# A change to a kernel

A Trainium2 kernel in raw Bass. Each change is traced through the code before it is run; then its result is given, and at the end why.

## The inputs

From the reference program:

~~~python
kernel_name = 'mk_gnn_resnorm_d2_gnn_r8_ee3a6b'
~~~

The reference program's inputs, by name, type and shape:

~~~text
x: float32 [6250, 512]
src: int32 [100000]
dst: int32 [100000]
L0_gnn_w_self: float32 [512, 512]
L0_gnn_w_neigh: float32 [512, 512]
L0_gnn_bias: float32 [512]
L0_gnn_gamma: float32 [512]
L0_gnn_beta: float32 [512]
L1_gnn_W_l: float32 [512, 512]
L1_gnn_b_l: float32 [512]
L1_gnn_W_r: float32 [512, 512]
L1_gnn_gamma: float32 [512]
L1_gnn_beta: float32 [512]
~~~

## The kernel

This version passes the check below. Lines that stand in the diff are not repeated here, as marked.

~~~python
from contextlib import ExitStack
# ... lines 2 to 7 stand in the diff
AX_X = mybir.AxisListType.X
N, E, D = 6250, 100000, 512
EPS = 1e-5
PN = 125
NT = N // PN
# ... lines 13 to 25 stand in the diff
    c = np.zeros((128, C_ALL), np.float32)
    p = np.arange(128)
    c[:, C_ID:C_ID + 128] = np.eye(128)
    c[:, C_IOTA:C_IOTA + 128] = p
    thr = np.where(p < HI, PN * p, PN * (p - HI + 1))
    c[:, C_THR:C_THR + 128] = thr
    c[:, C_TRI:C_TRI + 128] = p[None, :] < p[:, None]
    c[:, C_ONE:C_ONE + 128] = 1.0
    c[:, C_THRC] = thr
    c[:, C_BASE:C_BASE + NT] = PN * np.arange(NT)
    c[:, C_DUMP] = N + p
    c[:, C_EPS] = EPS
    return c
def wait(eng, sem, value):
    if not isinstance(value, int) or value > 0:
        eng.wait_ge(sem, value)
def hold(eng, sem, value, tick):
# ... lines 43 to 54 stand in the diff
            return ctx.enter_context(nc.sbuf_tensor(name, shape, dt))
        def pb(name, shape, dt=F32):
            return ctx.enter_context(nc.psum_tensor(name, shape, dt))
        def sem(name):
            return ctx.enter_context(nc.semaphore(name))
        cst = sb("cst", [128, C_ALL])
        w = sb("w", [128, 2, 2, KC, D])
        vec = sb("vec", [128, 6, D])
# ... lines 63 to 93 stand in the diff
        agg = sb("agg", [128, 2, D])
        aT = sb("aT", [128, 2, KC, 128])
        ext = sb("ext", [125, DX])
        cntm = sb("cntm", [128, 2])
        rcnt = sb("rcnt", [128, 2])
        rcall = sb("rcall", [128, NT])
        hb = sb("hb", [128, D])
        hn = sb("hn", [128, D])
        hg = sb("hg", [128, D])
        ha = sb("ha", [128, D])
        u = sb("u", [128, D])
        st = sb("st", [128, 2, 6])
        mv = sb("mv", [128, 2, 2])
        sd = sb("sd", [128, 3])
        rstd = sb("rstd", [128, 4])
        x1o = sb("x1o", [128, 2, D])
        hs = sb("hs", [128, D])
        h1o = sb("h1o", [128, 2, D])
        gi = sb("gi", [125, 2], I32)
        gf = sb("gf", [125, 1])
        grow = sb("grow", [125, DX])
        gold = sb("gold", [125, DX])
        same = sb("same", [125, 125])
# ... lines 117 to 123 stand in the diff
        psH = pb("psH", [128, 2, D])
        psS = pb("psS", [128, D])
        s_const, s_w, s_vec, s_dall = sem("s_const"), sem("s_w"), sem("s_vec"), sem("s_dall")
        s_pad, s_drow, s_tick, s_link = sem("s_pad"), sem("s_drow"), sem("s_tick"), sem("s_link")
        s_before, s_rowi, s_startc, s_falls, s_flagr, s_flag = [sem("s_" + n) for n in ("before", "rowi", "startc", "falls", "flagr", "flag")]
        s_pcount, s_pstart, s_pfalls, s_pflag = [sem("s_p" + n) for n in ("count", "start", "falls", "flag")]
        s_win = [sem(f"s_win{k}") for k in range(2)]
        s_idx = sem("s_idx")
# ... lines 132 to 137 stand in the diff
        s_cnt, s_rc, s_rca = sem("s_cnt"), sem("s_rc"), sem("s_rca")
        s_agg, s_at, s_aT = sem("s_agg"), sem("s_at"), sem("s_aT")
        s_ext, s_extu = sem("s_ext"), sem("s_extu")
        s_h = sem("s_h")
        s_hb, s_st, s_mv, s_rs, s_hn, s_hg, s_ha, s_u = [sem("s_" + n) for n in ("hb", "st", "mv", "rs", "hn", "hg", "ha", "u")]
        s_st2, s_mv2, s_rs2, s_x1, s_v1, s_rs3, s_hs, s_h1 = [sem("s_" + n) for n in ("st2", "mv2", "rs2", "x1", "v1", "rs3", "hs", "h1")]
        s_sd, s_sd2, s_sd3 = sem("s_sd"), sem("s_sd2"), sem("s_sd3")
        s_stx = [sem(f"s_stx{k}") for k in range(2)]
        s_sth = [sem(f"s_sth{k}") for k in range(2)]
        s_base, s_extz, s_zero, s_gi, s_gr, s_gf, s_gd, s_same, s_gs, s_gnew, s_gto, s_gout, s_gone = [
            sem("s_" + n) for n in ("base", "extz", "zero", "gi", "gr", "gf", "gd", "same", "gs", "gnew", "gto", "gout", "gone")]
        s_gstep = sem("s_gstep")
        block = ctx.enter_context(nc.Block())
        table = [x, h1]
        T = NT
        @block.sync
        def _(sp):
            sp.dma_start(cst[:, :], consts).then_inc(s_const, 16)
            sp.dma_start(dall[:, 0:ER], dst.rearrange("(p e) -> p e", p=125)).then_inc(s_dall, 16)
            sp.wait_ge(s_pad, 1)
            with nc.allow_non_contiguous_dma(reason="one column of the next row's first edges"):
                sp.dma_start(dall[0:124, ER:ER + 1],
                             dst.rearrange("(p e) -> p e", p=125)[1:125, 0:1]).then_inc(s_dall, 16)
            sp.dma_start(vec[:, :, :], vecs.rearrange("p (v d) -> p v d", v=6)).then_inc(s_vec, 16)
            sp.dma_start(w[:, :, :, :, :].rearrange("p l s c d -> p (l s c d)"), wT).then_inc(s_w, 16)
            sp.wait_ge(s_flag, 1)
            flag = sp.value_load(flagi[0:1, 0:1], min_val=0, max_val=1)
            def load_window(t, k, j):
                hold(sp, s_win[k], 32 * j, s_tick)
                at = sp.value_load(starti[0:1, bass.ds(t, 1)], min_val=0, max_val=E - CAP)
                sp.dma_start(wsrc[:, bass.ds(t * CH, CH)],
# ... lines 169 to 174 stand in the diff
                    hold(sp, s_xt, t + L * T - 1, s_tick)
                    sp.dma_start(xs[0:PN, k, :], table[L][bass.ds(t * PN, PN), :]).then_inc(s_xs[k], 16)
                    if L == 1:
# ... lines 178 to 184 stand in the diff
                        sp.dma_start(ext[:, :], sums[bass.ds(t * PN, PN), :]).then_inc(s_ext, 16)
                def store(t, k, j):
                    hold(sp, s_x1, t + L * T + 1, s_tick)
                    sp.dma_start((x1 if L == 0 else out)[bass.ds(t * PN, PN), :], x1o[0:PN, k, :]).then_inc(s_stx[k], 16)
                    if L == 0:
                        hold(sp, s_h1, t + 1, s_tick)
                        sp.dma_start(h1[bass.ds(t * PN, PN), :], h1o[0:PN, k, :]).then_inc(s_sth[k], 16)
                if L == 1:
                    for k in range(2):
                        sp.wait_ge(s_sth[k], 16 * (NT // 2))
                        sp.wait_ge(s_stx[k], 16 * (NT // 2))
                with sp.If(flag):
                    if L == 0:
                        sp.wait_ge(s_extz, 1)
                    else:
                        sp.wait_ge(s_ext, 16 * NT)
                        sp.wait_ge(s_extz, 2)
                    with sp.Fori(0, NT + 1) as i:
                        sp.dma_start(sums[bass.ds(i * PN, PN), :], ext[:, :]).then_inc(s_zero, 16)
                        hold(sp, s_zero, 16 * (i + 1 + L * (NT + 1)), s_tick)
                    with sp.Fori(0, GT) as g:
                        sp.dma_start(gi[:, 0:1], src[bass.ds(g * 125, 125)].rearrange("(p c) -> p c", c=1)).then_inc(s_gi, 16)
                        sp.dma_start(gi[:, 1:2], dst[bass.ds(g * 125, 125)].rearrange("(p c) -> p c", c=1)).then_inc(s_gi, 16)
                        hold(sp, s_gone, g + L * GT + 1, s_tick)
                tile(0, 0, 0)
                tile(1, 1, 0)
                store(0, 0, 0)
                with sp.Fori(1, NT // 2) as i:
                    tile(2 * i, 0, i)
                    store(2 * i - 1, 1, i - 1)
                    tile(2 * i + 1, 1, i)
                    store(2 * i, 0, i)
# ... lines 217 to 222 stand in the diff
            hold(pool, s_rowi, 1, s_tick)
            pool.indirect_dma_start(drow[:, :], None, dst.rearrange("(p e) -> p e", p=125),
                                    bass.IndirectOffsetOnAxis(ap=rowi[:, 0:1], axis=0)).then_inc(s_drow, 16)
            hold(pool, s_flag, 1, s_tick)
            flag = pool.value_load(flagi[0:1, 0:1], min_val=0, max_val=1)
            for L in range(2):
                if L == 1:
                    for k in range(2):
                        hold(pool, s_sth[k], 16 * (NT // 2), s_tick)
                with pool.If(flag):
                    hold(pool, s_zero, 16 * (NT + 1) * (L + 1), s_tick)
                    with pool.Fori(0, GT) as g:
                        n = g + L * GT
                        hold(pool, s_gi, 32 * (n + 1), s_tick)
                        pool.indirect_dma_start(grow[:, 0:D], None, table[L],
                                                bass.IndirectOffsetOnAxis(ap=gi[:, 0:1], axis=0)).then_inc(s_gr, 16)
                        pool.indirect_dma_start(gold[:, :], None, sums,
                                                bass.IndirectOffsetOnAxis(ap=gi[:, 1:2], axis=0)).then_inc(s_gr, 16)
                        hold(pool, s_gnew, n + 1, s_tick)
                        hold(pool, s_gto, n + 1, s_tick)
                        pool.indirect_dma_start(sums, bass.IndirectOffsetOnAxis(ap=gto[:, 0:1], axis=0),
                                                gold[:, :], None).then_inc(s_gout, 16)
                        hold(pool, s_gout, 16 * (n + 1), s_tick)
                        pool.sem_inc(s_gone, 1)
                def tile(t, k, j):
                    if L == 0:
                        hold(pool, s_win[k], 32 * (j + 1), s_tick)
                    hold(pool, s_desc, (t + L * T - 1) * CH, s_tick)
# ... lines 251 to 268 stand in the diff
            pe.matmul(psX[:, 0, 0:1], ones[0:1, :], flags[:, 2:3], start=True, stop=True).then_inc(s_pflag, 1)
            pe.wait_ge(s_flag, 1)
            flag = pe.value_load(flagi[0:1, 0:1], min_val=0, max_val=1)
            pe.wait_ge(s_w, 16)
            pe.wait_ge(s_base, 1)
            for L in range(2):
                with pe.If(flag):
                    with pe.Fori(0, GT) as g:
                        n = g + L * GT
                        pe.wait_ge(s_gf, n + 1)
                        pe.matmul(psS[0:125, 0:125], gf[:, 0:1].to_broadcast([125, 125]), ident[0:125, 0:125],
                                  start=True, stop=True).then_inc(s_gd, 1)
# ... lines 281 to 364 stand in the diff
            def link(ins):
                linked[0] += 1
                ins.then_inc(s_link, 1)
# ... lines 368 to 373 stand in the diff
                            ALU.is_gt).then_inc(s_before, 1)
            v.wait_ge(s_pcount, 1)
            link(v.tensor_scalar(rowf[:, :], psS[:, 0:1], 124.0, None, ALU.min))
            v.tensor_copy(rowi[:, :], rowf[:, :]).then_inc(s_rowi, 1)
            v.wait_ge(s_drow, 16)
            link(v.tensor_copy(drowf[:, :], drow[:, :]))
            link(v.tensor_scalar(drowl[:, :], drowf[:, :], cst[:, C_THRC:C_THRC + 1], None, ALU.is_lt))
            link(v.tensor_reduce(below[:, :], drowl[:, :], AX_X, ALU.add))
            v.scalar_tensor_tensor(out=startc[:, :], in0=rowf[:, :], scalar=float(ER), in1=below[:, :],
                                   op0=ALU.mult, op1=ALU.add).then_inc(s_startc, 1)
# ... lines 384 to 392 stand in the diff
            link(v.tensor_scalar(flags[:, 1:2], longest[:, :], CAP + 0.5, None, ALU.is_gt))
            v.tensor_tensor(flags[:, 2:3], flags[:, 0:1], flags[:, 1:2], ALU.max).then_inc(s_flagr, 1)
            v.wait_ge(s_flagr, 1)
# ... lines 396 to 402 stand in the diff
            v.wait_ge(s_vec, 16)
            def general(L):
                v.memset(ext[:, :], 0.0).then_inc(s_extz, 1)
                with v.Fori(0, GT) as g:
                    n = g + L * GT
                    v.wait_ge(s_gi, 32 * (n + 1))
                    v.tensor_copy(gf[:, :], gi[:, 1:2]).then_inc(s_gf, 1)
                    v.wait_ge(s_gd, n + 1)
                    v.tensor_scalar(same[:, :], psS[0:125, 0:125], gf[:, 0:1], None, ALU.is_equal).then_inc(s_same, 1)
                    v.wait_ge(s_same, n + 1)
                    v.tensor_tensor(mask[:, :], same[:, :], cst[0:125, C_TRI:C_TRI + 125], ALU.mult).then_inc(s_gstep, 1)
                    v.wait_ge(s_gstep, 5 * n + 1)
                    v.tensor_reduce(rank[:, 0:1], mask[:, :], AX_X, ALU.max).then_inc(s_gstep, 1)
                    v.tensor_tensor(rank[:, 1:2], cst[0:125, C_DUMP:C_DUMP + 1], gf[:, :], ALU.subtract).then_inc(s_gstep, 1)
                    v.wait_ge(s_gstep, 5 * n + 3)
                    v.tensor_tensor(rank[:, 2:3], rank[:, 0:1], rank[:, 1:2], ALU.mult).then_inc(s_gstep, 1)
                    v.wait_ge(s_gstep, 5 * n + 4)
                    v.tensor_tensor(gto[:, :], rank[:, 2:3], gf[:, :], ALU.add).then_inc(s_gto, 1)
# ... lines 421 to 427 stand in the diff
                with v.If(flag):
                    if L == 1:
                        v.wait_ge(s_extu, NT)
                    general(L)
                def keys(t, k, j):
                    n = t + L * T
                    if L == 0:
                        v.wait_ge(s_win[k], 32 * (j + 1))
                    wait(v, s_used, (n - 1) * CH)
                    v.tensor_tensor(key[:, k, :], wdst[:, bass.ds(t * CH, CH)],
                                    base[:, bass.ds(t, 1)].to_broadcast([128, CH]), ALU.subtract).then_inc(s_key, 1)
# ... lines 439 to 456 stand in the diff
                        v.reciprocal(rcnt[0:PN, k:k + 1], cntm[0:PN, k:k + 1]).then_inc(s_rc, 1)
# ... lines 458 to 518 stand in the diff
    import concourse.bacc as bacc
    from concourse.bass_utils import run_bass_kernel_spmd
    w = np.stack([np.asarray(a) for a in (L0_gnn_w_self, L0_gnn_w_neigh, L1_gnn_W_r, L1_gnn_W_l)])
    w = w.reshape(2, 2, D, KC, 128).transpose(4, 0, 1, 3, 2)
    vecs = np.stack([np.asarray(a) for a in (L0_gnn_bias, L0_gnn_gamma, L0_gnn_beta, L1_gnn_gamma, L1_gnn_beta,
                                             L1_gnn_b_l)])
    arrays = {
        "x": np.ascontiguousarray(x), "src": np.ascontiguousarray(src), "dst": np.ascontiguousarray(dst),
        "wT": np.ascontiguousarray(w.reshape(128, 4 * KC * D)),
        "vecs": np.ascontiguousarray(np.broadcast_to(vecs.reshape(1, 6 * D), (128, 6 * D))),
        "consts": constants(np),
    }
    nc = bacc.Bacc("TRN2", target_bir_lowering=False, num_devices=1)
    ins = [nc.dram_tensor(n, a.shape, mybir.dt.from_np(a.dtype), kind="ExternalInput").ap() for n, a in arrays.items()]
    out = nc.dram_tensor("out", (N, D), F32, kind="ExternalOutput").ap()
    h1 = nc.dram_tensor("h1", (N, D), F32, kind="Internal").ap()
    x1 = nc.dram_tensor("x1", (N, D), F32, kind="Internal").ap()
    sums = nc.dram_tensor("sums", (N + PN, DX), F32, kind="Internal").ap()
    build(nc, *ins, out, h1, x1, sums)
    r = run_bass_kernel_spmd(nc, [arrays], core_ids=[0])
    return r.results[0]["out"]
~~~

## The check

Each version is built for the chip and then run in the instruction-level simulator with its race detector on. The run must end, and the outputs must be finite and agree with the reference within bounds. A version can fail by a data race, a semaphore race, a deadlock, NaN or inf, wrong values, a read of memory that it has not written, or a refusal by the build. The simulator fills memory that was never written with NaN and refuses most reads of bytes that still belong to an earlier tile. The race detector takes semaphore waits and drains, with what follows from them, as order. Queue order serves between TensorE's matmuls and transposes, except in the row-tile case below; on another engine it does not order a compute instruction's write after an earlier compute instruction's read, whatever the distance. It also counts as data races, when nothing orders them, two engines on one PSUM bank and 32-partition quadrant, reads included; two matmuls from different row tiles of one tiling mode into one bank and quadrant; and two Pool instructions in which different Q7 cores both read or both write the same 16 partitions, the cores being counted from each operand's start partition. A wait on an engine's compute instruction covers its earlier compute instructions. Most reads of SBUF or PSUM bytes last written under another tensor's name are refused, padding included.

## Change 1, to the kernel above

~~~diff
--- before.py
+++ after.py
@@ -2,6 +2,7 @@
 import concourse.bass as bass
 from concourse import mybir
 F32 = mybir.dt.float32
+F32R = mybir.dt.float32r
 I32 = mybir.dt.int32
 ALU = mybir.AluOpType
 ACT = mybir.ActivationFunctionType
@@ -13,13 +14,17 @@
 CH = 17
 CAP = CH * 128
 KC = D // 128
+WHOLE = (3, 7, 11, 15)
+SPLIT = tuple(c for c in range(CH) if c not in WHOLE)
+NS = len(SPLIT)
+PARTS = 6
 ER = E // 125
 GT = E // 125
 HI = 64
 FAR = 1.0e6
 DX = D + 2
 C_ID, C_IOTA, C_THR, C_TRI, C_ONE = 0, 128, 256, 384, 512
-C_THRC, C_BASE, C_DUMP = 640, 641, 641 + NT
+C_THRC, C_BASE, C_DUMP = 640, 641, 643 + NT
 C_EPS = C_DUMP + 1
 C_ALL = C_EPS + 1
 def constants(np):
@@ -43,12 +48,18 @@
     wait(eng, sem, value)
     if not isinstance(value, int):
         eng.sem_inc(tick, 1)
-def over_tiles(eng, body):
-    body(0, 0, 0)
-    body(1, 1, 0)
+def over_periods(eng, period):
+    period(0, 0, 0, -1, True, False)
+    period(1, 1, 0, 0, True, True)
     with eng.Fori(1, NT // 2) as i:
-        body(2 * i, 0, i)
-        body(2 * i + 1, 1, i)
+        period(2 * i, 0, i, i - 1, True, True)
+        period(2 * i + 1, 1, i, i, True, True)
+    period(NT, 0, NT // 2, NT // 2 - 1, False, True)
+def last_in_slot(n, i):
+    if i >= PARTS:
+        return n * CH + SPLIT[i - PARTS] + 1
+    last = max(q for q in range(NS) if q % PARTS == i)
+    return (n - 1) * CH + SPLIT[last] + 1
 def build(nc, x, src, dst, wT, vecs, consts, out, h1, x1, sums):
     with ExitStack() as ctx:
         def sb(name, shape, dt=F32):
@@ -63,31 +74,34 @@
         ident = cst[:, C_ID:C_ID + 128]
         iota = cst[:, C_IOTA:C_IOTA + 128]
         ones = cst[:, C_ONE:C_ONE + 128]
+        rows = sb("rows", [128, CH, D])
+        scratch = rows[:, :, :].rearrange("p c d -> p (c d)")
         dall = sb("dall", [125, ER + 1], I32)
-        dallf = sb("dallf", [125, ER + 1])
+        dallf = scratch[0:125, 0:ER + 1]
         before = sb("before", [125, 128])
         rowf = sb("rowf", [128, 1])
         rowi = sb("rowi", [128, 1], I32)
         drow = sb("drow", [128, ER], I32)
-        drowf = sb("drowf", [128, ER])
-        drowl = sb("drowl", [128, ER])
+        drowf, drowl = scratch[:, 1024:1024 + ER], scratch[:, 2048:2048 + ER]
         below = sb("below", [128, 1])
         far = sb("far", [128, 1])
         startc = sb("startc", [128, 1])
         falls = sb("falls", [125, 1])
         startr = sb("startr", [1, NT])
-        starti = sb("starti", [1, NT], I32)
+        starti = sb("starti", [1, NT + 2], I32)
         length = sb("length", [1, NT])
         longest = sb("longest", [1, 1])
         flags = sb("flags", [1, 3])
         flagi = sb("flagi", [1, 1], I32)
-        base = sb("base", [128, NT])
-        wsrc = sb("wsrc", [128, NT * CH], I32)
-        wdst = sb("wdst", [128, NT * CH], I32)
+        base = sb("base", [128, NT + 2])
+        wsrc = sb("wsrc", [128, (NT + 2) * CH], I32)
+        wdst = sb("wdst", [128, (NT + 2) * CH], I32)
         idx = sb("idx", [128, 2, CH], I32)
         key = sb("key", [128, 2, CH])
-        hot = sb("hot", [128, 2, CH, 128])
-        rows = sb("rows", [128, CH, D])
+        hot = sb("hot", [128, 2, CH, 128], F32R)
+        high = sb("high", [128, PARTS, D], F32R)
+        low = sb("low", [128, PARTS, D], F32R)
+        ones2 = sb("ones2", [128, 2], F32R)
         xs = sb("xs", [128, 2, D])
         xr = sb("xr", [128, 2, D])
         xT = sb("xT", [128, 2, KC, 128])
@@ -117,7 +131,7 @@
         mask = sb("mask", [125, 125])
         rank = sb("rank", [125, 3])
         gto = sb("gto", [125, 1], I32)
-        psA = pb("psA", [128, D])
+        psA = pb("psA", [128, 2, D])
         psC = pb("psC", [128, 2, D // 2])
         psX = pb("psX", [128, KC, 128])
         psT = pb("psT", [128, KC, 128])
@@ -132,6 +146,7 @@
         s_desc = sem("s_desc")
         s_row = [sem(f"s_row{c}") for c in range(CH)]
         s_used = sem("s_used")
+        s_high, s_low = sem("s_high"), sem("s_low")
         s_key, s_hot = sem("s_key"), sem("s_hot")
         s_xs = [sem(f"s_xs{k}") for k in range(2)]
         s_xt, s_xT = sem("s_xt"), sem("s_xT")
@@ -169,6 +184,8 @@
                              src[bass.ds(at, CAP)].rearrange("(p c) -> p c", c=CH)).then_inc(s_win[k], 16)
                 sp.dma_start(wdst[:, bass.ds(t * CH, CH)],
                              dst[bass.ds(at, CAP)].rearrange("(p c) -> p c", c=CH)).then_inc(s_win[k], 16)
+            load_window(0, 0, 0)
+            load_window(1, 1, 0)
             for L in range(2):
                 def load_rows(t, k, j):
                     hold(sp, s_u, t + L * T - 1, s_tick)
@@ -178,7 +195,7 @@
                         sp.dma_start(xr[0:PN, k, :], x1[bass.ds(t * PN, PN), :]).then_inc(s_xs[k], 16)
                 def tile(t, k, j):
                     if L == 0:
-                        load_window(t, k, j)
+                        load_window(t + 2, k, j + 1)
                     load_rows(t, k, j)
                     with sp.If(flag):
                         hold(sp, s_extu, t + L * T, s_tick)
@@ -217,6 +234,7 @@
                 store(NT - 1, 1, NT // 2 - 1)
             for k in range(2):
                 sp.wait_ge(s_stx[k], 16 * NT)
+                sp.wait_ge(s_win[k], 32 * (NT // 2 + 1))
         @block.gpsimd
         def _(pool):
             pool.memset(dall[:, ER:ER + 1], 1 << 20).then_inc(s_pad, 1)
@@ -251,18 +269,25 @@
                     pool.tensor_copy(idx[:, k, :], wsrc[:, bass.ds(t * CH, CH)]).then_inc(s_idx, 1)
                     hold(pool, s_idx, t + L * T + 1, s_tick)
                     for c in range(CH):
-                        hold(pool, s_used, (t + L * T - 1) * CH + c + 1, s_tick)
+                        if c in SPLIT:
+                            hold(pool, s_low, (t + L * T - 1) * NS + SPLIT.index(c) + 1, s_tick)
+                        else:
+                            hold(pool, s_used, (t + L * T - 1) * CH + c + 1, s_tick)
                         pool.indirect_dma_start(rows[:, c, :], None, table[L],
                                                 bass.IndirectOffsetOnAxis(ap=idx[:, k, c:c + 1], axis=0),
                                                 engine_sem=s_desc).then_inc(s_row[c], 16)
-                over_tiles(pool, tile)
+                tile(0, 0, 0)
+                tile(1, 1, 0)
+                with pool.Fori(1, NT // 2) as i:
+                    tile(2 * i, 0, i)
+                    tile(2 * i + 1, 1, i)
         @block.tensor
         def _(pe):
             pe.wait_ge(s_const, 16)
             pe.wait_ge(s_before, 1)
             pe.matmul(psS[:, 0:1], before[:, :], ones[0:125, 0:1], start=True, stop=True).then_inc(s_pcount, 1)
             pe.wait_ge(s_startc, 1)
-            pe.matmul(psA[0:1, 0:128], startc[:, :], ident, start=True, stop=True).then_inc(s_pstart, 1)
+            pe.matmul(psA[0:1, 0, 0:128], startc[:, :], ident, start=True, stop=True).then_inc(s_pstart, 1)
             pe.wait_ge(s_falls, 1)
             pe.matmul(psT[0:1, 0, 0:1], falls[:, :], ones[0:125, 0:1], start=True, stop=True).then_inc(s_pfalls, 1)
             pe.wait_ge(s_flagr, 1)
@@ -281,84 +306,111 @@
                         pe.wait_ge(s_same, n + 1)
                         pe.wait_ge(s_gr, 32 * (n + 1))
                         pe.matmul(psX[0:125, 0, 0:2], same[:, :], grow[:, D:DX], start=True, stop=True)
-                        pe.matmul(psA[0:125, :], same[:, :], grow[:, 0:D], start=True, stop=True).then_inc(s_gs, 1)
-                def tile(t, k, j):
+                        pe.matmul(psA[0:125, 0, :], same[:, :], grow[:, 0:D], start=True, stop=True).then_inc(s_gs, 1)
+                def visit(t, k, c):
                     n = t + L * T
-                    def dense(src_sb, s, c, first, last):
-                        return pe.matmul(psH[0:PN, k, :], src_sb[:, k, c, 0:PN], w[:, L, s, c, :],
-                                         start=first, stop=last)
-                    pe.wait_ge(s_hot, n + 1)
+                    if c == 0:
+                        pe.wait_ge(s_hot, n + 1)
+                        wait(pe, s_agg, n - 1)
+                        if L == 0:
+                            wait(pe, s_cnt, n - 1)
+                    if c in SPLIT:
+                        pe.wait_ge(s_low, n * NS + SPLIT.index(c) + 1)
+                    else:
+                        pe.wait_ge(s_row[c], 16 * (n + 1))
+                    first, last = c == 0, c == CH - 1
                     if L == 0:
-                        wait(pe, s_cnt, n - 1)
+                        pe.matmul(psC[0:PN, k, 0:2], hot[:, k, c, 0:PN], ones2[:, :], start=first, stop=last)
+                    if last:
+                        with pe.If(flag):
+                            pe.wait_ge(s_ext, 16 * (n + 1))
+                            if L == 0:
+                                pe.matmul(psC[0:PN, k, 0:2], ident[0:PN, 0:PN], ext[:, D:DX],
+                                          start=False, stop=False, skip_group_check=True)
+                            pe.matmul(psA[0:PN, k, :], ident[0:PN, 0:PN], ext[:, 0:D], start=False, stop=False,
+                                      skip_group_check=True).then_inc(s_extu, 1)
+                    if c in SPLIT:
+                        b = SPLIT.index(c) % PARTS
+                        pe.matmul(psA[0:PN, k, :], hot[:, k, c, 0:PN], high[:, b, :], start=first, stop=False)
+                        pe.matmul(psA[0:PN, k, :], hot[:, k, c, 0:PN], low[:, b, :], start=False,
+                                  stop=last).then_inc(s_used, 1)
+                    else:
+                        pe.matmul(psA[0:PN, k, :], hot[:, k, c, 0:PN].bitcast(F32), rows[:, c, :], start=first,
+                                  stop=last).then_inc(s_used, 1)
+                def product(n, k, source, s, q):
+                    m = pe.matmul(psH[0:PN, k, :], source[:, k, q, 0:PN], w[:, L, s, q, :],
+                                  start=(s == 0 and q == 0), stop=(s == 1 and q == KC - 1))
+                    if s == 1 and q == KC - 1:
+                        m.then_inc(s_h, 1)
+                def dense_step(t, k, j, c):
+                    n = t + L * T
+                    if c == 0:
+                        pe.wait_ge(s_xs[k], 16 * (j + 1) if L == 0 else 16 * (NT // 2) + 32 * (j + 1))
+                        wait(pe, s_xT, n)
+                        for q in range(KC):
+                            m = pe.transpose(psX[:, q, 0:PN], xs[0:PN, k, q * 128:(q + 1) * 128], ident[0:PN, 0:PN])
+                        m.then_inc(s_xt, 1)
+                    if c == 1:
+                        pe.wait_ge(s_agg, n + 1)
+                        wait(pe, s_aT, n)
+                        for q in range(KC):
+                            m = pe.transpose(psT[:, q, 0:PN], agg[0:PN, k, q * 128:(q + 1) * 128], ident[0:PN, 0:PN])
+                        m.then_inc(s_at, 1)
+                    if 2 <= c < 2 + KC:
+                        if c == 2:
+                            pe.wait_ge(s_xT, n + 1)
+                            wait(pe, s_hb, n - 1)
+                        product(n, k, xT, 0, c - 2)
+                    if 2 + KC <= c < 2 + 2 * KC:
+                        if c == 2 + KC:
+                            pe.wait_ge(s_aT, n + 1)
+                        product(n, k, aT, 1, c - 2 - KC)
+                def period(t, k, j, jp, chunks, dense):
                     for c in range(CH):
-                        pe.wait_ge(s_row[c], 16 * (n + 1))
-                        if L == 0:
-                            pe.matmul(psC[0:PN, k, 0:1], hot[:, k, c, 0:PN], ones[:, 0:1],
-                                      start=(c == 0), stop=(c == CH - 1))
-                        if c == CH - 1:
-                            with pe.If(flag):
-                                pe.wait_ge(s_ext, 16 * (n + 1))
-                                if L == 0:
-                                    pe.matmul(psC[0:PN, k, 0:1], ident[0:PN, 0:PN], ext[:, D:D + 1],
-                                              start=False, stop=False, skip_group_check=True)
-                                pe.matmul(psA[0:PN, :], ident[0:PN, 0:PN], ext[:, 0:D], start=False, stop=False,
-                                          skip_group_check=True).then_inc(s_extu, 1)
-                        pe.matmul(psA[0:PN, :], hot[:, k, c, 0:PN], rows[:, c, :], start=(c == 0),
-                                  stop=(c == CH - 1)).then_inc(s_used, 1)
-                        if c == CH - 3:
-                            pe.wait_ge(s_xs[k], 16 * (j + 1) if L == 0 else 16 * (NT // 2) + 32 * (j + 1))
-                            wait(pe, s_xT, n)
-                            for q in range(KC):
-                                m = pe.transpose(psX[:, q, 0:PN], xs[0:PN, k, q * 128:(q + 1) * 128], ident[0:PN, 0:PN])
-                            m.then_inc(s_xt, 1)
-                    pe.wait_ge(s_xT, n + 1)
-                    wait(pe, s_hb, n - 1)
-                    dense(xT, 0, 0, True, False)
-                    dense(xT, 0, 1, False, False)
-                    pe.wait_ge(s_agg, n + 1)
-                    for q in range(KC):
-                        m = pe.transpose(psT[:, q, 0:PN], agg[0:PN, k, q * 128:(q + 1) * 128], ident[0:PN, 0:PN])
-                    m.then_inc(s_at, 1)
-                    dense(xT, 0, 2, False, False)
-                    dense(xT, 0, 3, False, False)
-                    pe.wait_ge(s_aT, n + 1)
-                    for c in range(KC):
-                        m = dense(aT, 1, c, False, c == KC - 1)
-                    m.then_inc(s_h, 1)
-                over_tiles(pe, tile)
+                        if chunks:
+                            visit(t, k, c)
+                        if dense:
+                            dense_step(t - 1, 1 - k, jp, c)
+                over_periods(pe, period)
         @block.scalar
         def _(act):
             act.wait_ge(s_const, 16)
             for L in range(2):
-                def tile(t, k, j):
-                    n = t + L * T
-                    act.wait_ge(s_xt, n + 1)
-                    act.activation(xT[:, k, :, 0:PN], psX[:, :, 0:PN], ACT.Copy).then_inc(s_xT, 1)
-                    act.wait_ge(s_used, CH * (n + 1))
-                    act.wait_ge(s_rc, n + 1)
-                    act.activation(agg[0:PN, k, :], psA[0:PN, :], ACT.Copy, scale=rcnt[0:PN, k:k + 1]).then_inc(s_agg, 1)
-                    act.wait_ge(s_at, n + 1)
-                    act.activation(aT[:, k, :, 0:PN], psT[:, :, 0:PN], ACT.Copy).then_inc(s_aT, 1)
-                def deviations(t, k, j):
+                def split(t, k, c):
+                    n, i = t + L * T, SPLIT.index(c)
+                    act.wait_ge(s_row[c], 16 * (n + 1))
+                    wait(act, s_used, last_in_slot(n, i))
+                    act.activation(high[:, i % PARTS, :], rows[:, c, :], ACT.Copy).then_inc(s_high, 1)
+                def dense_step(t, k, c):
                     n = t + L * T
                     eps = cst[0:PN, C_EPS:C_EPS + 1]
-                    if L == 0:
+                    if c == 0:
+                        act.wait_ge(s_used, CH * (n + 1))
+                        act.wait_ge(s_rc, n + 1)
+                        act.activation(agg[0:PN, k, :], psA[0:PN, k, :], ACT.Copy,
+                                       scale=rcnt[0:PN, k:k + 1]).then_inc(s_agg, 1)
+                    if c == 1:
+                        act.wait_ge(s_xt, n + 1)
+                        act.activation(xT[:, k, :, 0:PN], psX[:, :, 0:PN], ACT.Copy).then_inc(s_xT, 1)
+                    if c == 2:
+                        act.wait_ge(s_at, n + 1)
+                        act.activation(aT[:, k, :, 0:PN], psT[:, :, 0:PN], ACT.Copy).then_inc(s_aT, 1)
+                    if c == 11 and L == 0:
                         act.wait_ge(s_mv, n + 1)
                         act.activation(sd[0:PN, 0:1], mv[0:PN, 0, 1:2], ACT.Sqrt, bias=eps).then_inc(s_sd, 1)
-                    act.wait_ge(s_mv2, n + 1)
-                    act.activation(sd[0:PN, 1:2], mv[0:PN, 1, 1:2], ACT.Sqrt, bias=eps).then_inc(s_sd2, 1)
-                    if L == 0:
+                    if c == 14:
+                        act.wait_ge(s_mv2, n + 1)
+                        act.activation(sd[0:PN, 1:2], mv[0:PN, 1, 1:2], ACT.Sqrt, bias=eps).then_inc(s_sd2, 1)
+                    if c == 15 and L == 0:
                         act.wait_ge(s_v1, n + 1)
                         act.activation(sd[0:PN, 2:3], rstd[0:PN, 2:3], ACT.Sqrt, bias=eps).then_inc(s_sd3, 1)
-                tile(0, 0, 0)
-                deviations(0, 0, 0)
-                tile(1, 1, 0)
-                with act.Fori(1, NT // 2) as i:
-                    deviations(2 * i - 1, 1, i - 1)
-                    tile(2 * i, 0, i)
-                    deviations(2 * i, 0, i)
-                    tile(2 * i + 1, 1, i)
-                deviations(NT - 1, 1, NT // 2 - 1)
+                def period(t, k, j, jp, chunks, dense):
+                    for c in range(CH):
+                        if chunks and c in SPLIT:
+                            split(t, k, c)
+                        if dense:
+                            dense_step(t - 1, 1 - k, c)
+                over_periods(act, period)
         @block.vector
         def _(v):
             linked = [0]
@@ -368,6 +420,7 @@
                 v.wait_ge(s_link, linked[0])
             link(v.memset(grow[:, D:DX], 1.0))
             v.wait_ge(s_const, 16)
+            link(v.tensor_copy(ones2[:, :], ones[:, 0:2]))
             v.wait_ge(s_dall, 32)
             link(v.tensor_copy(dallf[:, :], dall[:, :]))
             v.tensor_scalar(before[:, :], cst[0:125, C_THR:C_THR + 128], dallf[:, ER - 1:ER], None,
@@ -384,9 +437,10 @@
             link(v.tensor_tensor(drowf[0:125, :], dallf[:, 0:ER], dallf[:, 1:ER + 1], ALU.is_gt))
             v.tensor_reduce(falls[:, :], drowf[0:125, :], AX_X, ALU.add).then_inc(s_falls, 1)
             v.wait_ge(s_pstart, 1)
-            link(v.tensor_scalar(startr[:, :], psA[0:1, 0:NT], float(E - CAP), None, ALU.min))
-            link(v.tensor_copy(starti[:, :], startr[:, :]))
-            link(v.tensor_tensor(length[:, :], psA[0:1, HI:HI + NT], startr[:, :], ALU.subtract))
+            link(v.tensor_scalar(startr[:, :], psA[0:1, 0, 0:NT], float(E - CAP), None, ALU.min))
+            link(v.memset(starti[:, :], 0))
+            link(v.tensor_copy(starti[:, 0:NT], startr[:, :]))
+            link(v.tensor_tensor(length[:, :], psA[0:1, 0, HI:HI + NT], startr[:, :], ALU.subtract))
             link(v.tensor_reduce(longest[:, :], length[:, :], AX_X, ALU.max))
             v.wait_ge(s_pfalls, 1)
             link(v.tensor_scalar(flags[:, 0:1], psT[0:1, 0, 0:1], 0.5, None, ALU.is_gt))
@@ -396,7 +450,7 @@
             v.tensor_copy(flagi[:, :], flags[:, 2:3]).then_inc(s_flag, 1)
             v.wait_ge(s_pflag, 1)
             link(v.tensor_scalar(far[:, :], psX[:, 0, 0:1], FAR, None, ALU.mult))
-            v.tensor_scalar(base[:, :], cst[:, C_BASE:C_BASE + NT], far[:, 0:1], None, ALU.add).then_inc(s_base, 1)
+            v.tensor_scalar(base[:, :], cst[:, C_BASE:C_BASE + NT + 2], far[:, 0:1], None, ALU.add).then_inc(s_base, 1)
             v.wait_ge(s_base, 1)
             v.wait_ge(s_flag, 1)
             flag = v.value_load(flagi[0:1, 0:1], min_val=0, max_val=1)
@@ -421,7 +475,7 @@
                     v.wait_ge(s_gs, n + 1)
                     v.tensor_tensor(gold[:, D:DX], gold[:, D:DX], psX[0:125, 0, 0:2], ALU.add).then_inc(s_gstep, 1)
                     v.wait_ge(s_gstep, 5 * n + 5)
-                    v.tensor_tensor(gold[:, 0:D], gold[:, 0:D], psA[0:125, :], ALU.add).then_inc(s_gnew, 1)
+                    v.tensor_tensor(gold[:, 0:D], gold[:, 0:D], psA[0:125, 0, :], ALU.add).then_inc(s_gnew, 1)
             for L in range(2):
                 if L == 1:
                     v.wait_ge(s_used, CH * NT)
@@ -439,18 +493,25 @@
                     v.wait_ge(s_key, n + 1)
                     v.tensor_tensor(hot[:, k, :, :], iota.unsqueeze(1).to_broadcast([128, CH, 128]),
                                     key[:, k, :].unsqueeze(2).to_broadcast([128, CH, 128]), ALU.is_equal).then_inc(s_hot, 1)
-                def normal(b, src_sb, s_in, s_stats, s_mvs, s_dev, s_out, n):
+                def moments(b, src_sb, s_in, s_stats, s_mvs, n):
                     v.wait_ge(s_in, n + 1)
                     v.bn_stats(st[0:PN, b, :], src_sb).then_inc(s_stats, 1)
                     hold(v, s_stats, n + 1, s_tick)
                     v.bn_aggr(mv[0:PN, b, :], st[0:PN, b, :]).then_inc(s_mvs, 1)
+                def inverse(b, s_dev, s_out, n):
                     v.wait_ge(s_dev, n + 1)
-                    v.reciprocal(rstd[0:PN, b:b + 1], sd[0:PN, b:b + 1]).then_inc(s_out, 1)
+                    r = (0, 1, 3)[b]
+                    v.reciprocal(rstd[0:PN, r:r + 1], sd[0:PN, b:b + 1]).then_inc(s_out, 1)
                     v.wait_ge(s_out, n + 1)
-                def tile(t, k, j):
+                def split(t, k, c):
+                    n, i = t + L * T, SPLIT.index(c)
+                    v.wait_ge(s_high, n * NS + i + 1)
+                    v.tensor_tensor(low[:, i % PARTS, :], rows[:, c, :], high[:, i % PARTS, :].bitcast(F32),
+                                    ALU.subtract).then_inc(s_low, 1)
+                def dense_step(t, k, j, c):
                     n = t + L * T
-                    x_k = xs[0:PN, k, :]
-                    if L == 0:
+                    mv0, mv1 = mv[0:PN, 0, :], mv[0:PN, 1, :]
+                    if c == 0 and L == 0:
                         v.wait_ge(s_used, CH * (n + 1))
                         v.tensor_scalar(cntm[0:PN, k:k + 1], psC[0:PN, k, 0:1], 1.0, None, ALU.max).then_inc(s_cnt, 1)
                         v.wait_ge(s_cnt, n + 1)
@@ -458,61 +519,71 @@
                         v.wait_ge(s_rc, n + 1)
                         v.tensor_scalar(rcall[0:PN, bass.ds(t, 1)], rcnt[0:PN, k:k + 1], 1.0, None,
                                         ALU.mult).then_inc(s_rca, 1)
-                    else:
+                    if c == 0 and L == 1:
                         v.wait_ge(s_rca, NT)
                         v.wait_ge(s_agg, n - 1)
                         v.tensor_scalar(rcnt[0:PN, k:k + 1], rcall[0:PN, bass.ds(t, 1)], 1.0, None,
                                         ALU.mult).then_inc(s_rc, 1)
-                    mv0, mv1 = mv[0:PN, 0, :], mv[0:PN, 1, :]
+                    if c == 9:
+                        v.wait_ge(s_h, n + 1)
+                        wait(v, s_hn if L == 0 else s_ha, n)
+                        v.tensor_tensor(hb[0:PN, :], psH[0:PN, k, :], vec[0:PN, 0 if L == 0 else 5, :],
+                                        ALU.add).then_inc(s_hb, 1)
                     if L == 0:
-                        v.wait_ge(s_h, n + 1)
-                        wait(v, s_hn, n)
-                        v.tensor_tensor(hb[0:PN, :], psH[0:PN, k, :], vec[0:PN, 0, :], ALU.add).then_inc(s_hb, 1)
-                        normal(0, hb[0:PN, :], s_hb, s_st, s_mv, s_sd, s_rs, n)
-                        v.tensor_scalar(hn[0:PN, :], hb[0:PN, :], mv0[:, 0:1], rstd[0:PN, 0:1],
-                                        ALU.subtract, ALU.mult).then_inc(s_hn, 1)
-                        v.wait_ge(s_hn, n + 1)
-                        v.tensor_tensor(hg[0:PN, :], hn[0:PN, :], vec[0:PN, 1, :], ALU.mult).then_inc(s_hg, 1)
-                        v.wait_ge(s_hg, n + 1)
-                        v.tensor_tensor(ha[0:PN, :], hg[0:PN, :], vec[0:PN, 2, :], ALU.add).then_inc(s_ha, 1)
-                        v.wait_ge(s_ha, n + 1)
-                        v.scalar_tensor_tensor(out=u[0:PN, :], in0=ha[0:PN, :], scalar=0.0, in1=x_k,
-                                               op0=ALU.max, op1=ALU.add).then_inc(s_u, 1)
+                        if c == 9:
+                            moments(0, hb[0:PN, :], s_hb, s_st, s_mv, n)
+                        if c == 11:
+                            inverse(0, s_sd, s_rs, n)
+                            v.tensor_scalar(hn[0:PN, :], hb[0:PN, :], mv0[:, 0:1], rstd[0:PN, 0:1],
+                                            ALU.subtract, ALU.mult).then_inc(s_hn, 1)
+                            v.wait_ge(s_hn, n + 1)
+                            v.tensor_tensor(hg[0:PN, :], hn[0:PN, :], vec[0:PN, 1, :], ALU.mult).then_inc(s_hg, 1)
+                        if c == 12:
+                            v.wait_ge(s_hg, n + 1)
+                            v.tensor_tensor(ha[0:PN, :], hg[0:PN, :], vec[0:PN, 2, :], ALU.add).then_inc(s_ha, 1)
+                            v.wait_ge(s_ha, n + 1)
+                            v.scalar_tensor_tensor(out=u[0:PN, :], in0=ha[0:PN, :], scalar=0.0, in1=xs[0:PN, k, :],
+                                                   op0=ALU.max, op1=ALU.add).then_inc(s_u, 1)
                     else:
-                        v.wait_ge(s_h, n + 1)
-                        v.wait_ge(s_ha, n)
-                        v.tensor_tensor(hb[0:PN, :], psH[0:PN, k, :], vec[0:PN, 5, :], ALU.add).then_inc(s_hb, 1)
-                        v.wait_ge(s_hb, n + 1)
-                        v.wait_ge(s_xs[k], 16 * (NT // 2) + 32 * (j + 1))
-                        v.scalar_tensor_tensor(out=ha[0:PN, :], in0=hb[0:PN, :], scalar=0.0, in1=xr[0:PN, k, :],
-                                               op0=ALU.max, op1=ALU.add).then_inc(s_ha, 1)
-                        v.wait_ge(s_ha, n + 1)
-                        v.tensor_tensor(u[0:PN, :], ha[0:PN, :], xr[0:PN, k, :], ALU.add).then_inc(s_u, 1)
-                    normal(1, u[0:PN, :], s_u, s_st2, s_mv2, s_sd2, s_rs2, n)
-                    wait(v, s_stx[k], 16 * (j + L * (NT // 2)))
-                    v.tensor_scalar(x1o[0:PN, k, :], u[0:PN, :], mv1[:, 0:1], rstd[0:PN, 1:2],
-                                    ALU.subtract, ALU.mult).then_inc(s_x1, 1)
-                    if L == 0:
-                        v.tensor_scalar(rstd[0:PN, 2:3], mv1[:, 1:2], rstd[0:PN, 1:2], rstd[0:PN, 1:2],
-                                        ALU.mult, ALU.mult).then_inc(s_v1, 1)
-                        v.wait_ge(s_sd3, n + 1)
-                        v.reciprocal(rstd[0:PN, 3:4], sd[0:PN, 2:3]).then_inc(s_rs3, 1)
-                        v.wait_ge(s_rs3, n + 1)
+                        if c == 11:
+                            v.wait_ge(s_hb, n + 1)
+                            v.wait_ge(s_xs[k], 16 * (NT // 2) + 32 * (j + 1))
+                            v.scalar_tensor_tensor(out=ha[0:PN, :], in0=hb[0:PN, :], scalar=0.0, in1=xr[0:PN, k, :],
+                                                   op0=ALU.max, op1=ALU.add).then_inc(s_ha, 1)
+                        if c == 12:
+                            v.wait_ge(s_ha, n + 1)
+                            v.tensor_tensor(u[0:PN, :], ha[0:PN, :], xr[0:PN, k, :], ALU.add).then_inc(s_u, 1)
+                    if c == 13:
+                        moments(1, u[0:PN, :], s_u, s_st2, s_mv2, n)
+                    if c == 14:
+                        inverse(1, s_sd2, s_rs2, n)
+                        if L == 0:
+                            v.tensor_scalar(rstd[0:PN, 2:3], mv1[:, 1:2], rstd[0:PN, 1:2], rstd[0:PN, 1:2],
+                                            ALU.mult, ALU.mult).then_inc(s_v1, 1)
+                        wait(v, s_stx[k], 16 * (j + L * (NT // 2)))
+                        v.tensor_scalar(x1o[0:PN, k, :], u[0:PN, :], mv1[:, 0:1], rstd[0:PN, 1:2],
+                                        ALU.subtract, ALU.mult).then_inc(s_x1, 1)
+                    if c == 16 and L == 0:
                         v.wait_ge(s_x1, n + 1)
+                        inverse(2, s_sd3, s_rs3, n)
                         v.scalar_tensor_tensor(out=hs[0:PN, :], in0=x1o[0:PN, k, :], scalar=rstd[0:PN, 3:4],
                                                in1=vec[0:PN, 3, :], op0=ALU.mult, op1=ALU.mult).then_inc(s_hs, 1)
                         v.wait_ge(s_hs, n + 1)
                         wait(v, s_sth[k], 16 * j)
                         v.tensor_tensor(h1o[0:PN, k, :], hs[0:PN, :], vec[0:PN, 4, :], ALU.add).then_inc(s_h1, 1)
-                keys(0, 0, 0)
-                keys(1, 1, 0)
-                tile(0, 0, 0)
-                with v.Fori(1, NT // 2) as i:
-                    keys(2 * i, 0, i)
-                    tile(2 * i - 1, 1, i - 1)
-                    keys(2 * i + 1, 1, i)
-                    tile(2 * i, 0, i)
-                tile(NT - 1, 1, NT // 2 - 1)
+                def period(t, k, j, jp, chunks, dense):
+                    for c in range(CH):
+                        if dense and c == 0:
+                            dense_step(t - 1, 1 - k, jp, 0)
+                        if chunks and c in SPLIT:
+                            split(t, k, c)
+                        if chunks and c == 5:
+                            keys(t + 1, 1 - k, j + k)
+                        if dense and c > 0:
+                            dense_step(t - 1, 1 - k, jp, c)
+                if L == 0:
+                    keys(0, 0, 0)
+                over_periods(v, period)
 def kernel(x, src, dst, L0_gnn_w_self, L0_gnn_w_neigh, L0_gnn_bias, L0_gnn_gamma, L0_gnn_beta,
            L1_gnn_W_l, L1_gnn_b_l, L1_gnn_W_r, L1_gnn_gamma, L1_gnn_beta):
     import numpy as np
~~~

### Trace

1. Hunks in order.
- `F32R`; `WHOLE`, `SPLIT` (13 chunks), `NS`=13, `PARTS`=6; `C_DUMP` moves up by 2.
- `over_periods` runs dense work one tile late; `last_in_slot` gives an `s_used` value.
- `dallf`, `drowf`, `drowl` become views of `rows`; `starti`, `base`, `wsrc`, `wdst` grow by two tiles; `hot` becomes F32R; new `high`, `low`, `ones2`.
- `psA` becomes [128,2,D]; new `s_high`, `s_low`.
- SP loads windows two tiles ahead and waits on `s_win` at the end.
- Pool gates gathers on `s_low` or `s_used`.
- PE, ACT and DVE are rewritten per chunk; `keys` moves to c==5.

2. PSUM space. `psA` 2 banks, `psC` [2,256] fp32 = 1, `psX` 1, `psT` 1, `psH` 2, `psS` 1: 8 of 8. It fits.

3. SBUF bytes per partition. `w` 32768, `vec` 12288, `rows` 34816, `hot` 17408, `high`+`low` 24576, `xs`/`xr`/`xT`/`agg`/`aT`/`x1o`/`h1o` 28672, six [D] tiles 12288, `ext`/`grow`/`gold` 6168, `dall`+`drow` 6404, `wsrc`+`wdst` 7072, `cst` 2780, small tiles about 3000. Total near 188000, well below about 208 KiB.

4. Windows. Slot k gets j=0 up front, then j+1 from each L=0 tile: 26 loads, 32·26 = 832, matching `32 * (NT // 2 + 1)`. `hold(sp, s_win[k], 32 * j)` keeps one pair in flight per semaphore. Pool waits `32 * (j + 1)` for tile t. SP can issue window t+2 only after its own wait for 32(j+1) has passed, so the value 32(j+1) belongs to one pair. Tiles 50 and 51 read `starti[50:52]`, which the `memset` zeroes under `link`, before `s_flag`.

5. `keys(t + 1, 1 - k, j + k)`. For t=0, tile 1 waits `s_win[1]`≥32. For t=1, tile 2 has j=1 and waits `s_win[0]`≥64. For t=49, L=0: tile 50, slot 0, j=25, waits 832, which is reached; n=50. That call stands in for the absent `keys(0,0,0)` of L=1, whose PE wait is `s_hot`≥51. Count: 1+50 = 51, agreeing. The window for tile 50 starts at 0; tile 0's `startr` is also 0, because `thr[0]`=0 gives no row before and none below. `cst[C_BASE+50:C_BASE+52]` stays zero since only NT columns are filled, so `base[50]` = 0+far equals `base[0]`. The key is therefore right. The final call (n=100) waits `s_used`≥99·17, reachable, and is unused. Reuse of `hot[:,k]` waits `s_used`≥(n−1)·17, covering tile n−2's matmuls.

6. Ring of `high`/`low`. SPLIT = 0,1,2,4,5,6,8,9,10,12,13,14,16. For i=6 (c=8, slot 0) the wait is 17n+1, chunk 0 consumed. For i=0 the last user of slot 0 is q=12, c=16, giving 17n. For i=1 it is q=7, c=9: 17(n−1)+10. At n=0 these are ≤0 and skipped. DVE's `low` write follows `s_high`, which follows that wait. DVE's earlier read of `high` precedes PE's `s_low` wait, hence `s_used`. Both buffers are ordered.

7. Does the i=0 wait cycle? ACT `split(n,0)` needs tile n−1's chunk 16 consumed. That needs DVE `split(n−1,16)`, issued in the previous period before `dense_step(…,16)`. DVE at period start runs `dense_step(n−1,0)`: at L=0 it waits `s_used`≥17n; it produces `s_rc`, then `split(0)`. ACT does `split(0)`, then `agg` (needs `s_rc`, available). PE does `visit(0)` (needs `s_low`), then the `psX` transposes, `visit(1)`, and the `psT` transposes needing `s_agg`≥n. ACT `split(1)` precedes `xT`, which PE needs only at c=2. `s_h` comes at PE c=9 after `visit(9)`, whose `low` DVE issues before its c=9 dense step. `s_mv` (DVE c=9) feeds ACT c=11, `s_mv2` (c=13) feeds c=14, and `s_v1` (c=14) feeds c=15. No cycle appears.

8. Gathers into `rows`. A split chunk waits `s_low`, which follows ACT's read through `s_high`; PE reads `rows` only for WHOLE chunks, gated by `s_used`. The scratch views are last read by the `falls` reduce, and `s_flag` is a later DVE instruction that pool waits for. The name stays `rows`.

9. `psA` bank k. The `start` matmul waits `s_agg`≥n−1, the ACT read of tile n−2. ACT's read of tile n−1 is in the other bank. The prologue reads of `psA[0:1,0]` precede `s_flag`.

10. `psC`. Both k halves, columns 0–255 and 256–511, lie in one 2 KiB bank, partitions 0–124. The Trainium skill, "PSUM — Partial Sum Buffer", states that two engines collide on one bank and quadrant even at disjoint columns. DVE reads `psC[0:PN,k,0:1]` for tile n−1 in `dense_step(…,0)` after `s_used`≥17n, and increments `s_cnt` to n. PE's first write for tile n waits only `wait(pe, s_cnt, n - 1)`, which covers tile n−2. Is tile n−1's read ordered otherwise? In `visit`, c=0 is in SPLIT, so `pe.wait_ge(s_low, n*NS+1)` stands before the `psC` matmul. DVE's `period` issues `dense_step(t-1,…,0)` before `split(t,k,0)`, and a wait on a DVE instruction covers its earlier ones. The read thus precedes the write. In the other direction, tile n−1's last `psC` matmul precedes the one raising `s_used` to 17n. The groups are sequential, so the `start` clearing bits harms no open group. Closed.

11. `psX`, `psT`, `psH`. Transposes wait `s_xT`≥n and `s_aT`≥n, ACT's previous reads. `psH[k]` waits `s_hb`≥n−1; DVE reads bank k while PE touches neither until the next period's other bank. `xT[:,k]`/`aT[:,k]` overwrite versus tile n−2's products: ACT's waits on `s_xt`/`s_at` come from later PE instructions. `agg[:,k]` overwrite follows `s_used`, likewise later than the n−2 transposes.

12. Small statistics. `sd[:,0]` rewrite by ACT waits `s_mv`, a DVE instruction later than the previous reciprocal. `rcnt[k]` at L=0: ACT's read for n−2 is followed on ACT by `s_high` increments that DVE waited on. `mv[:,1]` rewrite follows `s_u`, `s_st2` waits later than the previous `x1o` and `s_v1` instructions. `u` rewrite follows the `s_ha` wait. `hs` and `hn` follow similar same-engine waits. `rstd[2:3]` rewrite follows the previous `s_sd3` wait.

13. SP order. `store(t−1)` follows `tile(t)`; `load_rows(t)` waits `s_u`≥n−1. `xs` of tile t is needed in period t+1, and `s_u` for t−2 comes in period t−1. `x1o` waits for the store of n−2, issued after `tile(n−1)`. At the layer change DVE waits `s_used`≥850, already met. Pool's L=1 gathers wait `s_sth` 400, and its `s_low` wait for n=50 starts at 49·13+1. No stall.

14. F32R legality and accuracy. `hot`, `high`, `low`, `ones2` are written by engines as F32R and paired F32R with F32R; WHOLE chunks bitcast `hot` to F32 against `rows`. Moving widths are 2 and 512, with 125 output partitions. One-hot values are exact, and `low` = `rows` − `high` restores what rounding drops. The Trainium skill does not say which shapes F32R matmuls require.

15. Weighing. No race, cycle or count mismatch follows from the printed lines. The riskiest new access is PE's `psC` write in the bank DVE reads, closed by the `s_low` wait at c=0 together with DVE's ordering of `dense_step` before `split`. The remaining exposure is a build rule on F32R operands. The forecast is a pass.

Verdict before the run: it passes the check (chance of passing: 62 in 100).

### Result

The version passed the check.

## Why change 1 passed

A near version failed with a semaphore race:

~~~text
SemaphoreRace: The program ends on core 0 but no engine of the core is ordered after these semaphore increments. Wait for each on core 0 before the program ends (a plain Pool drain also waits for Pool's own DMAs):
  semaphore $119 s_win1: SP (I-282) (incremented it to 816), SP (I-285) (incremented it to 832)
~~~

From that version to this one:

~~~diff
--- before.py
+++ after.py
@@ -235,4 +235,5 @@
             for k in range(2):
                 sp.wait_ge(s_stx[k], 16 * NT)
+                sp.wait_ge(s_win[k], 32 * (NT // 2 + 1))
         @block.gpsimd
         def _(pool):
~~~

SP now loads windows two tiles ahead, `load_window(t + 2, k, j + 1)`, so the last two loads are for tiles 50 and 51, which do not exist. Each slot gets 1 + 25 = 26 pairs, and 26·32 = 832.

Slot 0's last pair has a consumer: `keys(t + 1, 1 - k, j + k)` at t=49, k=1, j=24 waits `s_win[0]` ≥ 832. Slot 1's highest wait by Pool or DVE is for tile 49, `32 * (j + 1)` = 800, and SP's own `hold(sp, s_win[k], 32 * j, s_tick)` also stops at 800. The increments to 816 and 832 remain, likely the `wsrc` and `wdst` loads of tile 51. This fits the near version's message, which names those two values on `s_win1` and leaves out slot 0.

The rule comes from the message: some engine must be ordered after each DMA load's semaphore increment before the program ends. `sp.wait_ge(s_win[k], 32 * (NT // 2 + 1))` meets it. The kernel before the change needed no such line, since it loaded only windows 0 to 49 and Pool and DVE waited for each.

The other narrow place is `psC`, one bank for both k. DVE issues `dense_step(t - 1, 1 - k, jp, 0)` before `split(t, k, c)`, and PE waits on `s_low` before writing. Behaviour on the chip: not run.

The trace in hindsight. One slip is found: step 6's "At n=0 these are ≤0 and skipped" holds for i below 6 only, since the i=6 wait, 17n+1, is 1 at n=0 and is kept. The verdict does not rest on it. Step 4 decided it: 26 pairs, 832, matching the closing wait on `s_win`. It did not note that slot 1's last pair has no other waiter, while step 5's wait for 832 covers slot 0 only; step 15 ranked `psC` as the riskiest place instead. Step 10's ordering through `s_low` holds against the code. The result settles the doubt of steps 14 and 15 for the build and the simulator: the F32R operands are accepted and the values agree. Step 14's "`low` = `rows` − `high` restores what rounding drops" was a guess, and the pass shows nothing about it on the chip.

To carry over. When a change moves DMA loads ahead of their consumers so that the last ones run past the final tile, compare each semaphore's final count with its highest wait, slot by slot; a load issued by SP that nothing consumes still needs a wait before the program ends.
